# A change to a kernel

A Trainium2 kernel in raw Bass. Each change is traced through the code before it is run; then its result is given, and at the end why.

## The inputs

From the reference program:

~~~python
kernel_name = 'mk_seq_preln_d2_jaxref_r4_5a1958'
~~~

The reference program's inputs, by name, type and shape:

~~~text
L0_attn_x: float32 [2, 2048, 256]
L0_attn_Wq: float32 [256, 256]
L0_attn_Wk: float32 [256, 256]
L0_attn_Wv: float32 [256, 256]
L0_attn_Wa: float32 [256, 512]
L0_attn_Wg: float32 [256, 256]
L0_attn_Wo: float32 [256, 256]
L0_attn_gn_scale: float32 [256]
L0_attn_gn_bias: float32 [256]
L0_attn_ln1_scale: float32 [256]
L0_attn_ln1_bias: float32 [256]
L0_attn_W1: float32 [256, 1024]
L0_attn_b1: float32 [1024]
L0_attn_W2: float32 [1024, 256]
L0_attn_b2: float32 [256]
L0_attn_ln2_scale: float32 [256]
L0_attn_ln2_bias: float32 [256]
L0_ffn_gate_kernel: float32 [256, 64]
L0_ffn_w0: float32 [64, 256, 512]
L0_ffn_w1: float32 [64, 256, 512]
L0_ffn_wo: float32 [64, 512, 256]
L1_attn_norm_weight: float32 [256]
L1_attn_in_proj_w: float32 [1024, 256]
L1_attn_conv_w: float32 [512, 4]
L1_attn_conv_b: float32 [512]
L1_attn_x_proj_w: float32 [48, 512]
L1_attn_dt_proj_w: float32 [512, 16]
L1_attn_dt_proj_b: float32 [512]
L1_attn_A_log: float32 [512, 16]
L1_attn_D: float32 [512]
L1_attn_out_proj_w: float32 [256, 512]
L1_ffn_w_router: float32 [16, 256]
L1_ffn_gate_up_proj: float32 [16, 256, 1024]
L1_ffn_down_proj: float32 [16, 512, 256]
L1_ffn_w_gate: float32 [512, 256]
L1_ffn_w_up: float32 [512, 256]
L1_ffn_w_down: float32 [256, 512]
~~~

## The kernel

This version passes the check below. Parts that the changes do not touch are left out, as marked.

~~~python
import math
from contextlib import ExitStack
import concourse.bass as bass
from concourse import mybir
F32 = mybir.dt.float32
BF16 = mybir.dt.bfloat16
I32 = mybir.dt.int32
U32 = mybir.dt.uint32
ALU = mybir.AluOpType
ACT = mybir.ActivationFunctionType
AX = mybir.AxisListType
P = 128
T = 4096
D = 256
KD = D // P
BATCH = 2
BT = 512
NB = T // BT
SB = NB // BATCH
TPB = BT // P
# ... lines 21 to 23 left out
class Chain:
    def __init__(self, engine, sem, base=0):
        self.engine, self.sem, self.base, self.n = engine, sem, base, 0
    def mark(self, ins):
        self.n += 1
        ins.then_inc(self.sem, 1)
        return self.n
    def wait(self, n):
        self.engine.wait_ge(self.sem, self.base + n)
    def link(self, ins):
        self.wait(self.mark(ins))
def rsqrt(nc, chain, out, v, tmp):
    V = nc.vector
# ... lines 37 to 44 left out
    V = nc.vector
# ... lines 46 to 57 left out
NORM_STEPS = 2 * TPB + 1 + 2 + 3 * 4
class Memory:
    def __init__(self, nc, stack, tag):
        self.nc, self.stack, self.tag, self.sems = nc, stack, tag, []
    def sb(self, name, shape, dt=F32):
        return self.stack.enter_context(self.nc.sbuf_tensor(f"{self.tag}_{name}", shape, dt))
    def ps(self, name, shape, dt=F32):
        return self.stack.enter_context(self.nc.psum_tensor(f"{self.tag}_{name}", shape, dt))
# ... lines 66 to 74 left out
def gate_loop(nc, x_in, w_proj, XN, YS, SG, SUMS, ident, routes):
    TURN = 2.0 * math.pi * (1.0 - 2.0 ** -23)
    AR, AI_, K_, V_, Q_, G_ = range(6)
    SEQ = [(AR, 0), (AI_, 0), (AR, 1), (AI_, 1), (K_, 0), (V_, 0), (K_, 1), (V_, 1), (Q_, 0), (G_, 0), (Q_, 1), (G_, 1)]
    RING = 6
    slot = {fc: n for n, fc in enumerate(SEQ)}
    with ExitStack() as stack:
        m_ = Memory(nc, stack, "gl")
        W = m_.sb("w", [P, KD, 6 * D])
        XNB = m_.sb("xnb", [P, TPB, D])
        XT = m_.sb("xt", [P, KD, BT])
# ... lines 86 to 97 left out
        bank = [m_.ps(f"bank{i}", [P, BT]) for i in range(RING)]
# ... lines 99 to 106 left out
        with nc.Block() as block:
# ... lines 108 to 134 left out
            def _(pe):
# ... lines 136 to 139 left out
                def turn(i):
                    pe.wait_ge(s["xn_done"], i * TPB + TPB)
                    for j in range(TPB):
                        for c in range(KD):
                            mm = pe.transpose(pT[:, c, j * P:(j + 1) * P], XNB[:, j, c * P:(c + 1) * P], ident[:])
                    mm.then_inc(s["xt_raw"], 1)
                def project(i):
                    pe.wait_ge(s["xt_done"], i * KD + KD)
                    for n, (f, c) in enumerate(SEQ):
                        pe.wait_ge(bank_free[n % RING], i * 2 + (n // RING + 1))
                        for k in range(KD):
                            mm = pe.matmul(bank[n % RING][:], W[:, k, f * D + c * P:f * D + (c + 1) * P], XT[:, k],
# ... lines 152 to 159 left out
            def _(act):
                act.wait_ge(s["consts"], 3)
                A_ = nc.scalar.activation
# ... lines 163 to 168 left out
                def body(i, more):
# ... lines 170 to 181 left out
                    for c in range(KD):
                        act.wait_ge(s["m2_done"], i * KD + (c + 1))
                        A_(MAG[:, c], SQR[:, c], ACT.Sqrt).then_inc(s["mag_done"], 1)
# ... lines 185 to 187 left out
                    for c in range(KD):
                        act.wait_ge(s["t_done"], i * KD + (c + 1))
                        A_(PHI[:, c], TAN[:, c], ACT.Arctan).then_inc(s["atan_done"], 1)
                    for c in range(KD):
                        act.wait_ge(proj[Q_], i * KD + (c + 1))
                        A_(QS[:, c], bank_of(Q_, c), ACT.Copy).then_inc(free_of(Q_, c), 1)
                        act.wait_ge(proj[G_], i * KD + (c + 1))
                        A_((SG[:, c, i * BT:(i + 1) * BT] if isinstance(i, int) else SG[:, c, bass.ds(i * BT, BT)]), bank_of(G_, c), ACT.Silu).then_inc(free_of(G_, c), 1)
                    for c in range(KD):
                        act.wait_ge(s["turn_done"], i * KD + (c + 1))
                        A_(ABR[:, c], WR[:, c], ACT.Abs).then_inc(s["abs_done"], 1)
                        A_(SN[:, c], WR[:, c], ACT.Sin, scale=TURN)
                        act.wait_ge(s["abs_done"], i * KD + (c + 1))
                        A_(CS[:, c], ABR[:, c], ACT.Sin, scale=-TURN, bias=quarter[:]).then_inc(s["trig_done"], 1)
# ... lines 202 to 209 left out
            def _(dve):
                V = nc.vector
                pre = Chain(dve, s["pre"])
# ... lines 213 to 235 left out
                PER = 22 * KD
                def body(i, more):
# ... lines 238 to 264 left out
                    for c in range(KD):
# ... lines 266 to 269 left out
                        V.tensor_tensor_scan(UI[:, c], A[:, c], T2[:, c], c_u[:, c, 1:2], ALU.mult, ALU.add)\
                            .then_inc(s["u_done"], 1)
# ... lines 272 to 299 left out
def gate_ffn(nc, g, X, YS, SG, SUMS, ident):
    F = 4 * D
    FC = F // P
    with ExitStack() as stack:
        m_ = Memory(nc, stack, "gf")
# ... lines 305 to 310 left out
        AB = m_.sb("ab", [P, NB, KD, 2])
        Z = m_.sb("z", [P, KD, BT])
        XB = m_.sb("xb", [P, TPB, D])
        R, R2, X1N, X1, O2N = (m_.sb(n, [P, TPB, D]) for n in ("r", "r2", "x1n", "x1", "o2n"))
        XT, H = m_.sb("xt", [P, KD, BT]), m_.sb("h", [P, FC, BT])
# ... lines 316 to 320 left out
        s = {n: m_.sem(n) for n in ("gn_loaded", "wo_loaded", "loaded", "group_done", "st_done", "mean_done", "steps", "z_steps", "z_done", "wo_done",
# ... lines 322 to 325 left out
        with nc.Block() as block:
            @block.sync
            def _(sp):
# ... lines 329 to 333 left out
                for name in rows:
                    sp.dma_start(rows[name][:], g[name].partition_broadcast(P)).then_inc(s["loaded"], 16)
# ... lines 336 to 343 left out
            def _(pool):
# ... lines 345 to 352 left out
                pool.wait_ge(s["loaded"], LOADED)
# ... lines 354 to 377 left out
            def _(pe):
# ... lines 379 to 384 left out
                def wo(i):
                    pe.wait_ge(s["z_done"], i * KD + KD)
                    for j in range(TPB):
                        for k in range(KD):
                            mm = pe.matmul(pO[:, j], Z[:, k, j * P:(j + 1) * P], WO[:, k], start=(k == 0), stop=(k == KD - 1))
                        mm.then_inc(s["wo_done"], 1)
                def turn(i):
                    pe.wait_ge(s["x1_done"], i + 1)
                    for c in range(KD):
                        for j in range(TPB):
                            mm = pe.transpose(pTf[:, c, j * P:(j + 1) * P], X1[:, j, c * P:(c + 1) * P], ident[:])
                    mm.then_inc(s["xt_raw"], 1)
                def ffn(i):
                    pe.wait_ge(s["xt_done"], i * KD + KD)
                    for f in range(FC):
                        pe.wait_ge(s["h_free"], i * FC + (f + 1))
                        for k in range(KD):
                            mm = pe.matmul(pH[f % 2][:], W1[:, k, f * P:(f + 1) * P], XT[:, k], start=(k == 0), stop=(k == KD - 1))
                        mm.then_inc(s["h_ready"], 1)
                    pe.wait_ge(s["h_free"], i * FC + (FC + 2))
                    pe.wait_ge(s["o2n_done"], i * TPB + TPB)
                    for j in range(TPB):
                        for f in range(FC):
                            mm = pe.matmul(pW[:, j], H[:, f, j * P:(j + 1) * P], W2[:, f], start=(f == 0), stop=(f == FC - 1))
                        mm.then_inc(s["w2_done"], 1)
                pe.wait_ge(s["wo_loaded"], 16)
                wo(0)
                pe.wait_ge(s["loaded"], LOADED)
# ... lines 413 to 419 left out
            def _(act):
                act.wait_ge(s["loaded"], LOADED)
                def copy_xt(i):
                    act.wait_ge(s["xt_raw"], i + 1)
                    for c in range(KD):
                        nc.scalar.activation(XT[:, c], pTf[:, c], ACT.Copy).then_inc(s["xt_done"], 1)
# ... lines 426 to 436 left out
            def _(dve):
                V = nc.vector
                pre = Chain(dve, s["steps"])
# ... lines 440 to 451 left out
                pre.link(V.tensor_scalar(VAR[:], VAR[:], 1.0, 1e-6, ALU.mult, ALU.add))
                rsqrt(nc, pre, RS[:], VAR[:], TMP[:])
                gs = gns[:].unsqueeze(1).to_broadcast([P, BATCH, KD])
                gb = gnb[:].unsqueeze(1).to_broadcast([P, BATCH, KD])
                pre.link(V.tensor_tensor(RS[:], RS[:], gs, ALU.mult))
                pre.link(V.tensor_tensor(SQ[:], f_(0), RS[:], ALU.mult))
                pre.link(V.tensor_tensor(SQ[:], gb, SQ[:], ALU.subtract))
                for n, src in ((0, RS), (1, SQ)):
                    pre.link(V.tensor_copy(AB[:, :, :, n].rearrange("p (b s) c -> p b s c", b=BATCH),
                                           src[:].unsqueeze(2).to_broadcast([P, BATCH, SB, KD])))
                def z(i):
                    scale = lambda c, n: AB[:, bass.ds(i, 1), c, n] if not isinstance(i, int) else AB[:, i:i + 1, c, n]
                    for c in range(KD):
                        pre_z = V.tensor_scalar(Z[:, c], YS[:, c, bass.ds(i * BT, BT)], scale(c, 0), scale(c, 1), ALU.mult, ALU.add)
                        pre_z.then_inc(s["z_steps"], 1)
                        dve.wait_ge(s["z_steps"], i * KD + (c + 1))
                        V.tensor_tensor(Z[:, c], Z[:, c], SG[:, c, bass.ds(i * BT, BT)], ALU.mult).then_inc(s["z_done"], 1)
                def norm(i, base, psum, psum_done, residual, buf, out, out_done):
                    ch = Chain(dve, s["steps"], base)
# ... lines 471 to 479 left out
                PER = TPB + NORM_STEPS
# ... lines 481 to 487 left out
                n0 = pre.n
# ... lines 489 to 491 left out
                with dve.Fori(1, NB - 1) as i:
                    dve.wait_ge(s["x1_done"], i)
                    first(i, (i * 2 - 1) * PER + n0)
                    z(i + 1)
                    second(i - 1, (i * 2) * PER + n0)
                dve.wait_ge(s["x1_done"], NB - 1)
                first(NB - 1, (2 * NB - 3) * PER + n0)
                second(NB - 2, (2 * NB - 2) * PER + n0)
# ... lines 500 to 514 stand in the diff
        self.ys = out if self.direct else nc.dram_tensor(f"{tag}_ys", (T * k, D), F32).ap()
        self.listed = [m_.sem(f"listed{h}") for h in range(2)]
        self.fetched = m_.sem("fetched")
        self.rows_loaded, self.stored = [m_.sem(f"rows_loaded{n}") for n in range(8)], [m_.sem(f"stored{n}") for n in range(4)]
def route(nc, tag, X, gate, r, ident, shared=None):
    E, K = r.E, r.K
    FS = 512 // P
    with ExitStack() as stack:
        m_ = Memory(nc, stack, tag)
        G = m_.sb("gate", [P, KD, E])
        iota_i, iota = m_.sb("iota_i", [P, E], I32), m_.sb("iota", [P, E])
        part_i, part = m_.sb("part_i", [P, 1], I32), m_.sb("part", [P, 1])
        tri, ones = m_.sb("tri", [P, P], BF16), m_.sb("ones", [P, P], BF16)
        onef = m_.sb("onef", [P, E])
        entry = m_.sb("entry", [P, NT, K, 2], I32)
# ... lines 530 to 532 left out
        XN, XT = two("xn", [P, TPB, D]), two("xt", [P, KD, BT])
        SL = two("sl", [P, TPB, K], I32)
        V8, I8 = m_.sb("v8", [P, TPB, 8]), m_.sb("i8", [P, TPB, 8], U32)
        IDX, RK = m_.sb("idx", [P, TPB, K]), m_.sb("rk", [P, TPB, K])
# ... lines 537 to 542 left out
        LIST_I = m_.sb("list_i", [P, 1], I32)
        LST, LF = m_.sb("lst", [P, P, 2], I32), m_.sb("lf", [P, 2, P])
        pT = m_.ps("pT", [P, KD, BT])
        pL, pR = m_.ps("pL", [P, BT]), m_.ps("pR", [P, BT])
        pLt = pL[:, 0:TPB * E].rearrange("p (t e) -> p t e", e=E)
        pRt = pR[:, 0:(TPB + 1) * E].rearrange("p (t e) -> p t e", e=E)
        names = ["loaded", "consts", "pre", "steps", "pool_steps", "xn_done", "xw_done", "xt_raw", "xt_done", "logits_done",
                 "max_done", "index_done", "dif_done", "exp_done", "onehot_done", "rank_done", "slots_ready",
                 "owner_done", "owner_turned", "list_done", "list_turned", "split_done", "x_stored"]
        if shared:
            SW = [m_.sb(f"sw{n}", [P, KD, 512]) for n in range(2)]
            SD = m_.sb("sd", [P, FS, D])
            SIL, IN = m_.sb("sil", [P, 2, BT]), m_.sb("in", [P, FS, BT])
            pG, pU = m_.ps("pG", [P, 2, BT]), m_.ps("pU", [P, 2, BT])
            pS = pT[:].rearrange("p c (t d) -> p (c t) d", d=D)
# ... lines 558 to 562 left out
        def wait(engine, name, value):
            if value > 0:
                engine.wait_ge(s[name], value)
        with nc.Block() as block:
            @block.sync
            def _(sp):
                sp.dma_start(G[:], gate.rearrange("(k p) e -> p k e", p=P)).then_inc(s["loaded"], 16)
                if shared:
                    for dst, src in zip(SW, shared):
                        sp.dma_start(dst[:], src.rearrange("(k p) n -> p k n", p=P)).then_inc(s["loaded"], 16)
                    sp.dma_start(SD[:], shared[2].rearrange("(k p) n -> p k n", p=P)).then_inc(s["loaded"], 16)
                rows = r.rows[0:T].rearrange("(b t p) w -> b p t w", p=P, t=TPB)
                for b in range(NB):
                    sp.wait_ge(s["xw_done" if shared else "xn_done"], (b + 1) * TPB)
                    sp.dma_start(rows[b, :, :, 0:D], XN[b % 2][:]).then_inc(rows_stored[b % 2], 16)
                    if shared:
                        sp.wait_ge(s["shared_added"], b + 2)
                        sp.dma_start(rows[b, :, :, D:2 * D], X[:, b * TPB:(b + 1) * TPB]).then_inc(s["x_stored"], 16)
# ... lines 581 to 613 left out
            def _(pe):
                pe.wait_ge(s["consts"], 1)
                pe.wait_ge(s["loaded"], LOADED)
                if shared:
                    pe.sem_inc(s["shared_added"], 1)
                def turn(b):
# ... lines 620 to 623 left out
                    for c in range(KD):
                        for j in range(TPB):
                            mm = pe.transpose(pT[:, c, j * P:(j + 1) * P], XN[b % 2][:, j, c * P:(c + 1) * P], ident[:])
                    mm.then_inc(s["xt_raw"], 1)
                turn(0)
                for b in range(NB):
# ... lines 630 to 632 left out
                    for j in range(TPB):
                        for k in range(KD):
                            mm = pe.matmul(pLt[:, j], XT[b % 2][:, k, j * P:(j + 1) * P], G[:, k], start=(k == 0), stop=(k == KD - 1))
                    mm.then_inc(s["logits_done"], 1)
# ... lines 637 to 640 left out
                    if shared:
                        for f in range(FS):
                            if f >= 2:
                                pe.wait_ge(s["inner_done"], b * FS + (f - 1))
                            for w, out in zip(SW, (pG, pU)):
                                for k in range(KD):
                                    mm = pe.matmul(out[:, f % 2], w[:, k, f * P:(f + 1) * P], XT[b % 2][:, k], start=(k == 0), stop=(k == KD - 1))
                            mm.then_inc(s["gate_up"], 1)
                    pe.wait_ge(s["onehot_done"], b * TPB + TPB)
                    for j in range(TPB + 1):
                        pe.matmul(pRt[:, j], ident[:], COUNT[:], start=True, stop=False)
                        for q in range(j):
                            mm = pe.matmul(pRt[:, j], ones[:], OH[:, q], start=False, stop=(j == TPB and q == TPB - 1))
                        if j < TPB:
                            mm = pe.matmul(pRt[:, j], tri[:], OH[:, j], start=False, stop=True)
                    mm.then_inc(s["rank_done"], 1)
                    if shared:
# ... lines 658 to 660 left out
                        for j in range(TPB):
                            for f in range(FS):
                                mm = pe.matmul(pS[:, j], IN[:, f, j * P:(j + 1) * P], SD[:, f], start=(f == 0), stop=(f == FS - 1))
                        mm.then_inc(s["shared_done"], 1)
                pe.wait_ge(s["owner_done"], 1)
                pe.matmul(pL[0:1, 0:P], OWNER[:], ident[:], start=True, stop=True).then_inc(s["owner_turned"], 1)
                pe.wait_ge(s["split_done"], 2)
                for w in range(2):
                    mm = pe.transpose(pR[:, w * P:(w + 1) * P], LF[:, w], ident[:])
                mm.then_inc(s["list_turned"], 1)
            @block.scalar
            def _(act):
                def copy_xt(b):
                    act.wait_ge(s["xt_raw"], b + 1)
                    wait(act, "logits_done", b - 1)
                    for c in range(KD):
                        nc.scalar.activation(XT[b % 2][:, c], pT[:, c], ACT.Copy).then_inc(s["xt_done"], 1)
                copy_xt(0)
                for b in range(NB):
                    if b < NB - 1:
                        copy_xt(b + 1)
                    if shared:
                        for f in range(FS):
                            act.wait_ge(s["gate_up"], b * FS + (f + 1))
                            nc.scalar.activation(SIL[:, f % 2], pG[:, f % 2], ACT.Silu).then_inc(s["silu_done"], 1)
                        act.wait_ge(s["dif_done"], b + 1)
                        nc.scalar.activation(EX[:, b * TPB:(b + 1) * TPB], DIF[:, b * TPB:(b + 1) * TPB], ACT.Exp).then_inc(s["exp_done"], 1)
                if not shared:
                    act.wait_ge(s["dif_done"], NB)
                    nc.scalar.activation(EX[:], DIF[:], ACT.Exp).then_inc(s["exp_done"], 1)
            @block.vector
            def _(dve):
                V = nc.vector
                pre = Chain(dve, s["pre"])
# ... lines 695 to 707 left out
                def choose(b):
# ... lines 709 to 724 left out
                    for j in range(TPB):
                        out = OH[:, j] if K == 1 else OH0[:, j]
                        ins = V.tensor_scalar(out, iota[:], IDX[:, j, 0:1], None, ALU.is_equal)
                        if K == 1:
                            ins.then_inc(s["onehot_done"], 1)
# ... lines 730 to 736 left out
                def weigh(b):
                    a, e = b * TPB, (b + 1) * TPB
                    dve.wait_ge(s["exp_done"], b + 1)
# ... lines 740 to 745 left out
                def place(b):
# ... lines 747 to 784 left out
                if not shared:
                    dve.wait_ge(s["exp_done"], 1)
# ... lines 787 to 797 left out
                V.tensor_copy(r.place[:], pR[:, P:2 * P]).then_inc(s["list_done"], 1)
        m_.clear()
def expert_tiles(nc, tag, r, w_all, ident):
    BUF = 4
    FS = 512 // P
    N = r.tiles
    W = r.width
    TURN, AHEAD = 8, 6
    assert N % TURN == 0 and TURN % BUF == 0
    with ExitStack() as stack:
        m_ = Memory(nc, stack, tag)
# ... lines 809 to 812 left out
        WD = [w[:, 2 * KD * 512:].rearrange("p (f n) -> p f n", n=D) for w in WA]
        XR, Y = ring("xr", [P, W], TURN), ring("y", [P, D])
        XT, SIL, IN = ring("xt", [P, KD, P], 2), ring("sil", [P, FS, P], 2), ring("in", [P, FS, P], 2)
# ... lines 816 to 819 left out
        class Tile:
            def __init__(self, q, b):
                self.q, self.b, self.two, self.w = q, b, b % 2, b % BUF
                self.t = q * TURN + b
                self.use = q * (TURN // BUF) + b // BUF
# ... lines 825 to 828 left out
        def steps(engine, body):
# ... lines 830 to 836 left out
        with nc.Block() as block:
# ... lines 838 to 867 left out
            def _(pe):
                def turn(t):
                    pe.wait_ge(x_loaded[t.b], t.q * 16 + 16)
                    for k in range(KD):
                        mm = pe.transpose(pT[t.two][:, k * P:(k + 1) * P], XR[t.b][:, k * P:(k + 1) * P], ident[:])
                    mm.then_inc(s["xt_raw"], 1)
                def up(t):
                    pe.wait_ge(s["xt_done"], t.t + 1)
                    pe.wait_ge(w_loaded[t.w], t.use * 16 + 16)
                    for w, out, done in ((WG, pG, "gate_done"), (WU, pU, "up_done")):
                        for f in range(FS):
                            for k in range(KD):
                                mm = pe.matmul(out[t.two][:, f * P:(f + 1) * P], w[t.w][:, k, f * P:(f + 1) * P],
                                               XT[t.two][:, k], start=(k == 0), stop=(k == KD - 1))
                        mm.then_inc(s[done], 1)
                def down(t):
# ... lines 884 to 886 left out
                    for f in range(FS):
                        mm = pe.matmul(pY[t.two][:, 0:D], IN[t.two][:, f], WD[t.w][:, f], start=(f == 0), stop=(f == FS - 1))
                    mm.then_inc(s["down_done"], 1)
# ... lines 890 to 899 left out
            def _(act):
# ... lines 901 to 904 left out
                def step(t, first, last):
# ... lines 906 to 910 left out
                    nc.scalar.activation(SIL[t.two][:].rearrange("p f t -> p (f t)"), pG[t.two][:], ACT.Silu)\
                        .then_inc(s["silu_done"], 1)
                copy_xt(Tile(0, 0))
                steps(act, step)
            @block.vector
            def _(dve):
                def copy_y(t):
# ... lines 918 to 920 left out
                    if r.direct:
                        nc.vector.tensor_tensor(Y[t.w][:], XR[t.b][:, D:2 * D], pY[t.two][:, 0:D], ALU.add).then_inc(s["y_done"], 1)
                    else:
                        nc.vector.tensor_scalar(Y[t.w][:], pY[t.two][:, 0:D], 1.0, None, ALU.mult).then_inc(s["y_done"], 1)
# ... lines 925 to 933 left out
                steps(dve, step)
                copy_y(Tile(N // TURN - 1, TURN - 1))
        m_.clear()
def state_space(nc, g, X, r, ident):
    DI = 2 * D
    CI = DI // P
    N = 16
    TAPS = 4
    RING = 4
    GROUP = 4
    GROUPS = N // GROUP
    with ExitStack() as stack:
        m_ = Memory(nc, stack, "ss")
        WI, WO = m_.sb("wi", [P, KD, 2 * DI]), m_.sb("wo", [P, CI, D])
        WX, WT = m_.sb("wx", [P, CI, P]), m_.sb("wt", [N, DI])
        norm_w = m_.sb("norm_w", [P, KD])
        conv_w, conv_b, dt_b, skip = m_.sb("conv_w", [P, CI, TAPS]), m_.sb("conv_b", [P, CI]), m_.sb("dt_b", [P, CI]), m_.sb("skip", [P, CI])
        DECAY = m_.sb("decay", [P, CI, N])
        SEL = m_.sb("sel", [P, N], BF16)
        stats, mv = m_.sb("stats", [P, NT, 6]), m_.sb("mv", [P, NT, 2])
        rstd, tmp, var, rms, shift = (m_.sb(n, [P, NT]) for n in ("rstd", "tmp", "var", "rms", "shift"))
# ... lines 955 to 963 stand in the diff
        ROWS, BC2 = m_.sb("rows", [64, BT]), m_.sb("bc2", [P, BT], BF16)
        c_h = m_.sb("c_h", [P, N, CI])
        c_rows = nc.dram_tensor("ss_c_rows", (NB, N, BT), F32).ap()
# ... lines 967 to 974 stand in the diff
        c_loaded = [m_.sem(f"c_loaded{h}") for h in range(2)]
        starts_at = lambda b: b % SB == 0
        bank = lambda b, c: y[:, c] if b == 0 else Q[:]
        def wait(engine, name, value):
            if value > 0:
                engine.wait_ge(s[name], value)
        with nc.Block() as block:
            @block.sync
            def _(sp):
# ... lines 984 to 987 left out
                for dst, src in ((WI, g["in_w"]), (WO, g["out_w"]), (WX, g["xp_w"])):
                    sp.dma_start(dst[:], src.rearrange("(k p) n -> p k n", p=P)).then_inc(s["loaded"], 16)
                sp.dma_start(WT[:], g["dt_w"]).then_inc(s["loaded"], 16)
                for dst, name in ((DECAY, "A_log"), (conv_w, "conv_w")):
                    sp.dma_start(dst[:], g[name].rearrange("(c p) n -> p c n", p=P)).then_inc(s["loaded"], 16)
                for dst, name in ((norm_w, "norm_weight"), (conv_b, "conv_b"), (dt_b, "dt_b"), (skip, "skip")):
                    sp.dma_start(dst[:], g[name].rearrange("(c p) -> p c", p=P), allow_slow_non_contiguous=True)\
                        .then_inc(s["loaded"], 16)
                for b in range(1, NB):
                    fetch(b)
                def store_rows(b):
                    wait(sp, "bc1_done", b + 1)
# ... lines 1000 to 1018 left out
            def _(pool):
                pool.memset(SEL[:], 0.0).then_inc(s["sel_steps"], 1)
                for part in range(1, 4):
                    pool.wait_ge(s["sel_steps"], part)
                    pool.affine_select(out=SEL[:], in_=SEL[:], compare_op=ALU.not_equal, fill=1.0, base=-32 * part,
                                       pattern=[[-1, N]], channel_multiplier=1).then_inc(s["sel_steps"], 1)
                PER = 6
                def low_part(b, half):
# ... lines 1027 to 1029 left out
                    wait(pool, "exp_done", b + 1)
# ... lines 1031 to 1033 left out
                def step_size(b, half):
                    part = slice(2 * half, 2 * half + 2)
                    u, ln, x = DT[b % 2][:, part], LN1[:, part], XC[b % 2][:, part]
# ... lines 1037 to 1040 left out
                def gate(b):
                    wait(pool, "zs_done", b + 1)
                    for c in range(CI):
                        wait(pool, "skip_done", b * CI + (c + 1))
                        pool.tensor_tensor(DTX[b % 2][:, c], DTX[b % 2][:, c], ZS[:, c], ALU.mult).then_inc(s["yz_done"], 1)
                for b in range(NB):
                    prep, tail = b < NB - 1, b > 0
                    for n in range(N):
# ... lines 1049 to 1051 left out
                        if prep and not starts_at(b + 1):
                            pool.tensor_copy(c_h[:, n, :], h[:, :, BT - 1]).then_inc(s["carried"], 1)
                            wait(pool, "carried", (b - b // SB) * N + n + 1)
                        pool.wait_ge(c_loaded[q % 2], 16 * (q // 2 + 1))
                        pool.tensor_tensor(h[:], h[:], CS[q % 2][:, n % GROUP].unsqueeze(1).to_broadcast([P, CI, BT]), ALU.mult)\
# ... lines 1057 to 1059 left out
                        if prep and n in (10, 11):
                            low_part(b + 1, n - 10)
                        if prep and n in (12, 13):
# ... lines 1063 to 1065 left out
            def _(pe):
                pe.wait_ge(s["loaded"], LOADED)
                pe.wait_ge(s["sel_steps"], 4)
                def project(out, w, col, rhs, chunks):
                    for k in range(chunks):
                        mm = pe.matmul(out, w[:, k, col:col + P], rhs[:, k], start=(k == 0), stop=(k == chunks - 1))
                    return mm
                def turn(b, c):
                    if c == 0:
                        wait(pe, "h_done", b * TPB + TPB)
                        wait(pe, "z_done", (b - 1) * CI)
                    else:
                        wait(pe, "ht_done", b * KD + c)
                    for j in range(TPB):
                        mm = pe.transpose(Q[:, j * P:(j + 1) * P], HN[:, j, c * P:(c + 1) * P], ident[:])
                    mm.then_inc(s["t_raw"], 1)
                def x_part(b, c):
# ... lines 1083 to 1090 stand in the diff
                    elif b < NB - 1:
                        wait(pe, "u_done", (b + 2) * CI)
                    else:
# ... lines 1094 to 1100 stand in the diff
                def dt_proj(b, c):
                    if b == 0:
                        wait(pe, "bc1_done", 1)
                    elif c == 0:
                        wait(pe, "bc_done", b + 1)
                    else:
                        wait(pe, "u_done", b * CI + c)
                    pe.matmul(bank(b, c), WT[:, c * P:(c + 1) * P], ROWS[0:N, :], start=True, stop=True).then_inc(s["dt_raw"], 1)
                def spread(b, n):
                    wait(pe, "bc_done", b + 1)
# ... lines 1111 to 1113 left out
                def add_up(b, n):
                    wait(pe, "pr_done", b * N + n + 1)
                    if n == 0 and b == 0:
                        wait(pe, "u_done", CI)
                    elif n == 0:
                        wait(pe, "skip_done", b * CI)
                    for c in range(CI):
                        mm = pe.matmul(y[:, c], ident[:], H[n % RING][:, c], start=(n == 0), stop=(n == N - 1))
                    mm.then_inc(s["summed"], 1)
                def out_part(b, half):
# ... lines 1124 to 1130 stand in the diff
                        wait(pe, "out_done", b * 2 + 1)
                    for j in range(2):
                        t = (half * 2 + j) * P
                        for c in range(CI):
                            mm = pe.matmul(Q[:, j * D:(j + 1) * D], DTX[b % 2][:, c, t:t + P], WO[:, c], start=(c == 0), stop=(c == CI - 1))
                    mm.then_inc(s["out_raw"], 1)
                turn(0, 0)
# ... lines 1138 to 1144 stand in the diff
                spread(0, 0)
                for b in range(NB):
                    prep, tail = b < NB - 1, b > 0
                    for n in range(N):
                        if n < N - 1:
                            spread(b, n + 1)
                        elif prep:
                            spread(b + 1, 0)
                        if prep and n == 0:
                            turn(b + 1, 0)
                        if prep and n in (1, 2, 3, 4):
# ... lines 1156 to 1158 left out
                        if prep and n == 7:
                            x_proj(b + 1)
                        if prep and n in (8, 9):
                            dt_proj(b + 1, 2 * n - 16)
                        if n in (11, 12):
                            z_part(b, 2 * n - 22)
                        if n >= 2:
# ... lines 1166 to 1171 stand in the diff
                            dt_proj(b + 1, 2 * n - 15)
                        if n in (11, 12):
                            z_part(b, 2 * n - 21)
                add_up(NB - 1, N - 2)
                add_up(NB - 1, N - 1)
                out_part(NB - 1, 0)
                out_part(NB - 1, 1)
            @block.scalar
            def _(act):
# ... lines 1181 to 1186 stand in the diff
                    wait(act, "t_raw", b * KD)
                    wait(act, "dt_done", b * 2)
                    for j in range(TPB):
                        t = b * TPB + j
                        A_(HN[:, j], X[:, t], ACT.Identity, scale=rstd[:, t:t + 1], bias=shift[:, t:t + 1]).then_inc(s["h_done"], 1)
                def copy_ht(b, c):
                    wait(act, "t_raw", b * KD + (c + 1))
# ... lines 1194 to 1207 stand in the diff
                    A_(BC[b % 2][:], Q[:], ACT.Copy)
                    A_(ROWS[:], Q[0:64], ACT.Copy).then_inc(s["bc1_done"], 1)
                def copy_dt(b, c):
                    wait(act, "out_raw", b * 2 - 2)
                    wait(act, "dt_raw", b * CI + (c + 1))
                    q = bank(b, c)
                    A_(DTX[b % 2][:, c], q, ACT.Abs, bias=dt_b[:, c:c + 1])
                    A_(DT[b % 2][:, c], q, ACT.Relu, bias=dt_b[:, c:c + 1]).then_inc(s["u_done"], 1)
                def exponential(b):
                    wait(act, "u_done", b * CI + CI)
                    A_(DTX[b % 2][:], DTX[b % 2][:], ACT.Exp, scale=-1.0).then_inc(s["exp_done"], 1)
                def logarithm(b):
                    wait(act, "exp_done", b + 1)
                    wait(act, "dt_done", b * 2)
                    A_(LN1[:], DTX[b % 2][:], ACT.Ln, bias=1.0).then_inc(s["ln_done"], 1)
                def copy_z(b, c):
                    wait(act, "yz_done", b * CI)
                    wait(act, "z_raw", b * CI + (c + 1))
                    A_(ZS[:, c], Q[:], ACT.Copy).then_inc(s["z_done"], 1)
                def silu_z(b):
                    wait(act, "z_done", b * CI + CI)
                    A_(ZS[:], ZS[:], ACT.Silu).then_inc(s["zs_done"], 1)
                def decays(b, n):
                    wait(act, "dt_done", b * 2 + 2)
                    wait(act, "scanned", (b * N + n - 1) * 2)
                    for c in range(CI):
                        ins = A_(DA[n % 2][:, c], DT[b % 2][:, c], ACT.Exp, scale=DECAY[:, c, n:n + 1])
                    ins.then_inc(s["da_done"], 1)
                normalise(0)
                copy_ht(0, 0)
# ... lines 1238 to 1244 stand in the diff
                exponential(0)
                logarithm(0)
                wait(act, "added", (RING + 3) * TPB)
                decays(0, 0)
                for b in range(NB):
                    prep, tail = b < NB - 1, b > 0
                    for n in range(N):
                        if prep and n == 0:
# ... lines 1253 to 1260 stand in the diff
                            wait(act, "added", NB * TPB)
                        if n < N - 1:
                            decays(b, n + 1)
# ... lines 1264 to 1269 stand in the diff
                        if prep and n == 9:
                            exponential(b + 1)
                        if prep and n == 10:
                            logarithm(b + 1)
                        if n in (11, 12):
                            copy_z(b, 2 * n - 22)
                            copy_z(b, 2 * n - 21)
                        if n == 13:
                            silu_z(b)
                        if prep and n == N - 1:
                            decays(b + 1, 0)
            @block.vector
# ... lines 1282 to 1288 stand in the diff
                        t = b * TPB + j
                        V.scalar_tensor_tensor(X[:, t], Y[b][:, j, 0], r.weight[:, t, 0:1], X[:, t], ALU.mult, ALU.add)\
                            .then_inc(s["half_added"], 1)
                    for j in range(TPB):
                        t = b * TPB + j
                        wait(dve, "half_added", t + 1)
                        V.scalar_tensor_tensor(X[:, t], Y[b][:, j, 1], r.weight[:, t, 1:2], X[:, t], ALU.mult, ALU.add)\
                            .then_inc(s["added"], 1)
                def row_stats(first, count):
# ... lines 1298 to 1300 left out
                    norm_stats(nc, pre, lambda j: X[:, a + j], stats[:, a:b], mv[:, a:b], d, t, 1e-5, var=v)
                    pre.link(V.tensor_tensor(v, v, d, ALU.mult))
                    pre.link(V.tensor_tensor(v, v, d, ALU.mult))
                    rsqrt(nc, pre, q, v, t)
                    pre.link(V.tensor_tensor(q, q, v, ALU.mult))
                    pre.link(V.tensor_scalar(q, q, 1e-5, None, ALU.add))
                    pre.link(V.reciprocal(t, q))
                    pre.link(V.tensor_tensor(d, d, t, ALU.mult))
                    V.scalar_tensor_tensor(shift[:, a:b], mv[:, a:b, 0], -1.0, d, ALU.mult, ALU.mult).then_inc(s["stats_ready"], 1)
                def first_steps():
                    ch = Chain(dve, s["tail"])
                    for half in range(2):
                        part = slice(2 * half, 2 * half + 2)
                        e, u = DTX[0][:, part], DT[0][:, part]
                        wait(dve, "exp_done", 1)
                        ch.link(V.tensor_scalar(REST, e, 1.0, 1.0, ALU.add, ALU.subtract))
                        ch.link(V.tensor_tensor(REST, e, REST, ALU.subtract))
                        ch.link(V.tensor_tensor(u, u, REST, ALU.add))
                    for half in range(2):
                        part = slice(2 * half, 2 * half + 2)
                        u = DT[0][:, part]
                        wait(dve, "ln_done", 1)
# ... lines 1323 to 1341 stand in the diff
                    ch.link(V.tensor_scalar(BC2[:], Q[:], 1.0, None, ALU.mult))
                    V.tensor_scalar(bc[2 * 32:3 * 32], Q[2 * 32:3 * 32], 1.0, None, ALU.mult)
                    V.tensor_tensor(bc[3 * 32:], Q[3 * 32:], BC2[3 * 32:], ALU.subtract).then_inc(s["bc_done"], 1)
                def add_skip(b):
                    wait(dve, "summed", b * N + N)
                    for c in range(CI):
                        V.scalar_tensor_tensor(DTX[b % 2][:, c], XC[b % 2][:, c], skip[:, c:c + 1], y[:, c], ALU.mult, ALU.add)\
                            .then_inc(s["skip_done"], 1)
                def add_out(b, half):
                    wait(dve, "out_raw", b * 2 + (half + 1))
                    x = X[:, b * TPB + 2 * half:b * TPB + 2 * half + 2]
                    V.tensor_tensor(x, x, Q[:].rearrange("p (t d) -> p t d", d=D), ALU.add).then_inc(s["out_done"], 1)
                def half_step(b, n, half):
# ... lines 1355 to 1359 left out
                    V.tensor_tensor(DBU[:], DTX[b % 2][:, part], bB[:].unsqueeze(1).to_broadcast([P, 2, BT]), ALU.mult)\
# ... lines 1361 to 1364 left out
                    for c in (2 * half, 2 * half + 1):
                        first = 0.0 if starts_at(b) else c_h[:, n, c:c + 1]
                        ins = V.tensor_tensor_scan(H[n % RING][:, c], DA[n % 2][:, c], DBU[:, c % 2], first, ALU.mult, ALU.add)
                    ins.then_inc(s["scanned"], 1)
                add_experts(0)
                row_stats(0, 1)
                dve.wait_ge(s["loaded"], LOADED)
                dve.wait_ge(s["decay_done"], 1)
# ... lines 1373 to 1382 stand in the diff
                for b in range(NB):
                    prep, tail = b < NB - 1, b > 0
                    for n in range(N):
# ... lines 1386 to 1393 stand in the diff
                            split_bc(b + 1)
                        half_step(b, n, 1)
                add_skip(NB - 1)
                add_out(NB - 1, 0)
                add_out(NB - 1, 1)
        m_.clear()
def build(nc, g, out):
    with ExitStack() as stack:
# ... lines 1402 to 1408 stand in the diff
            SUMS = m_.sb("sums", [P, NB * KD * 4])
            gate_loop(nc, g["x"], g["w_proj"], X, YS, SG, SUMS, ident, (r0, r1))
            gate_ffn(nc, g, X, YS, SG, SUMS, ident)
        route(nc, "route0", X, g["router0"], r0, ident)
        expert_tiles(nc, "experts0", r0, g["w_all0"], ident)
        state_space(nc, g, X, r0, ident)
        route(nc, "route1", X, g["router1"], r1, ident, shared=(g["sh_gate"], g["sh_up"], g["sh_down"]))
        expert_tiles(nc, "experts1", r1, g["w_all1"], ident)
def mamba_layout(inputs):
# ... lines 1418 to 1420 left out
    return {"in_w": L("in_proj_w").T, "out_w": L("out_proj_w").T, "dt_w": L("dt_proj_w").T,
            "xp_w": np.concatenate([w[:16], w[:16], w[16:], w[16:], w[16:]]).T,
            "A_log": L("A_log"), "conv_w": L("conv_w"), "norm_weight": L("norm_weight"), "conv_b": L("conv_b"),
            "dt_b": L("dt_proj_b"), "skip": L("D")}
# ... lines 1425 to 1428 left out
def layout(inputs):
# ... lines 1430 to 1433 left out
    g["x"] = A("x").reshape(T, D)
# ... lines 1435 to 1446 left out
_OUTS = [((BATCH, T // BATCH, D), "float32")]
# ... lines 1448 to 1462 left out
~~~

## The check

Each version is built for the chip and then run in the instruction-level simulator with its race detector on. The run must end, and the outputs must be finite and agree with the reference within bounds. A version can fail by a data race, a semaphore race, a deadlock, NaN or inf, wrong values, a read of memory that it has not written, or a refusal by the build. The simulator fills memory that was never written with NaN and refuses most reads of bytes that still belong to an earlier tile.

## Change 1, to the kernel above

~~~diff
--- before.py
+++ after.py
@@ -500,15 +500,18 @@
                 second(NB - 1, (2 * NB - 1) * PER + n0)
         m_.clear()
 class Routing:
-    def __init__(self, nc, stack, tag, experts, k, width, out=None):
+    def __init__(self, nc, stack, tag, experts, k, width, out=None, before=None):
         m_ = Memory(nc, stack, tag)
         self.E, self.K, self.width = experts, k, width
         self.tiles = (T * k + experts * (P - 1)) // P
         self.tiles += -self.tiles % 4
         self.room = T // P
         self.weight = m_.sb("weight", [P, NT, k])
-        self.expert = m_.sb("expert", [1, P], I32)
-        self.token, self.place = m_.sb("token", [P, P], I32), m_.sb("place", [P, P], I32)
+        if before is None:
+            self.expert = m_.sb("expert", [1, P], I32)
+            self.token, self.place = m_.sb("token", [P, P], I32), m_.sb("place", [P, P], I32)
+        else:
+            self.expert, self.token, self.place = before.expert, before.token, before.place
         self.direct = out is not None
         self.lists = nc.dram_tensor(f"{tag}_lists", (experts * self.room + P, 2 * P), I32).ap()
         self.rows = nc.dram_tensor(f"{tag}_rows", (T + P, width), F32).ap()
@@ -955,9 +958,10 @@
         HN = m_.sb("hn", [P, TPB, D])
         REST = HN[:].rearrange("p (a t) d -> p a (t d)", a=2)
         XR = m_.sb("xr", [P, CI, TAPS - 1 + BT])
+        TAP = m_.sb("tap", [P, CI, TAPS, P])
         two = lambda name, shape, dt=F32: [m_.sb(f"{name}{b}", shape, dt) for b in range(2)]
         HT, XC, DT, DTX, BC = two("ht", [P, KD, BT]), two("xc", [P, CI, BT]), two("dt", [P, CI, BT]), two("dtx", [P, CI, BT]), two("bc", [P, BT], BF16)
-        ZS, LN1 = m_.sb("zs", [P, CI, BT]), m_.sb("ln1", [P, CI, BT])
+        ZS, LN1 = m_.sb("zs", [P, CI, BT]), XR[:, :, TAPS - 1:]
         DA, CS = two("da", [P, CI, BT]), two("cs", [P, GROUP, BT])
         H = [m_.sb(f"h{b}", [P, CI, BT]) for b in range(RING)]
         Y = [b[:].rearrange("p a t -> p (a t)").rearrange("p (j k d) -> p j k d", k=r.K, d=D) for b in H + CS + DA]
@@ -967,8 +971,8 @@
         y, DBU, bB = m_.ps("y", [P, CI, BT]), m_.ps("dbu", [P, 2, BT]), m_.ps("bB", [P, BT])
         Q = m_.ps("q", [P, BT])
         s = {n: m_.sem(n) for n in (
-            "loaded", "sel_steps", "decay_done", "pre", "stats_ready", "steps", "h_done", "t_raw", "ht_done", "x_raw", "x_done",
-            "z_raw", "z_done", "conv_done", "xc_done", "zs_done", "xp_raw", "bc1_done", "bc_done", "dt_raw", "u_done", "exp_done",
+            "loaded", "sel_steps", "decay_done", "pre", "stats_ready", "steps", "h_done", "t_raw", "ht_done", "x_raw",
+            "z_raw", "z_done", "taps_done", "conv_raw", "xc_done", "zs_done", "xp_raw", "bc1_done", "bc_done", "dt_raw", "u_done", "exp_done",
             "ln_done", "tail", "dt_done", "dtx_done", "spread", "da_done", "dbu_done", "scanned", "pr_done", "summed", "c_stored",
             "skip_done", "yz_done", "out_raw", "out_done", "half_added", "added", "carried", "xr_done")}
         fetched = [m_.sem(f"fetched{b}") for b in range(NB)]
@@ -1083,8 +1087,13 @@
                     if c == 0:
                         wait(pe, "ht_done", b * KD + KD)
                     elif b > 0:
-                        wait(pe, "conv_done", b * CI + c)
+                        wait(pe, "xc_done", b * CI + c)
                     project(bank(b, c), WI, c * P, HT[b % 2], KD).then_inc(s["x_raw"], 1)
+                def convolve(b, c):
+                    wait(pe, "xr_done", b * CI + (c + 1))
+                    for t in range(TAPS):
+                        mm = pe.matmul(bank(b, c), TAP[:, c, t], XR[:, c, t:t + BT], start=(t == 0), stop=(t == TAPS - 1))
+                    mm.then_inc(s["conv_raw"], 1)
                 def z_part(b, c):
                     if c > 0:
                         wait(pe, "z_done", b * CI + c)
@@ -1094,7 +1103,7 @@
                         wait(pe, "out_done", b * 2)
                     project(Q[:], WI, DI + c * P, HT[b % 2], KD).then_inc(s["z_raw"], 1)
                 def x_proj(b):
-                    wait(pe, "xc_done", b + 1)
+                    wait(pe, "xc_done", b * CI + CI)
                     if b > 1:
                         wait(pe, "out_done", (b - 1) * 2)
                     project(Q[:], WX, 0, XC[b % 2], CI).then_inc(s["xp_raw"], 1)
@@ -1124,7 +1133,7 @@
                     if half == 0:
                         wait(pe, "yz_done", b * CI + CI)
                         if b < NB - 2:
-                            wait(pe, "conv_done", (b + 3) * CI)
+                            wait(pe, "xc_done", (b + 3) * CI)
                         else:
                             wait(pe, "z_done", (b + 1) * CI)
                     else:
@@ -1138,7 +1147,9 @@
                 turn(0, 1)
                 for c in range(CI):
                     x_part(0, c)
-                wait(pe, "conv_done", CI)
+                wait(pe, "taps_done", 1)
+                for c in range(CI):
+                    convolve(0, c)
                 x_proj(0)
                 for c in range(CI):
                     dt_proj(0, c)
@@ -1166,6 +1177,8 @@
                             add_up(b, n - 2)
                         elif tail:
                             add_up(b - 1, n + N - 2)
+                        if prep and n in (1, 2, 3, 4):
+                            convolve(b + 1, n - 1)
                         if prep and n == 0:
                             turn(b + 1, 1)
                         if prep and n in (8, 9):
@@ -1181,6 +1194,10 @@
                 A_ = nc.scalar.activation
                 act.wait_ge(s["loaded"], LOADED)
                 A_(DECAY[:], DECAY[:], ACT.Exp).then_inc(s["decay_done"], 1)
+                for c in range(CI):
+                    for t in range(TAPS):
+                        tap = A_(TAP[:, c, t], ident[:], ACT.Copy, scale=conv_w[:, c, t:t + 1])
+                tap.then_inc(s["taps_done"], 1)
                 act.wait_ge(s["decay_done"], 2)
                 def normalise(b):
                     act.wait_ge(s["stats_ready"], 1 if b == 0 else 2)
@@ -1194,14 +1211,12 @@
                     A_(HT[b % 2][:, c], Q[:], ACT.Copy, scale=norm_w[:, c:c + 1]).then_inc(s["ht_done"], 1)
                 def copy_x(b, c):
                     wait(act, "x_raw", b * CI + (c + 1))
-                    q = bank(b, c)
-                    A_(XR[:, c, TAPS - 1:], q, ACT.Copy).then_inc(s["xr_done"], 1)
-                    wait(act, "xr_done", b * CI + (c + 1))
-                    A_(q, q, ACT.Identity, scale=conv_w[:, c, TAPS - 1:], bias=conv_b[:, c:c + 1]).then_inc(s["x_done"], 1)
-                def silu_x(b):
-                    wait(act, "conv_done", b * CI + CI)
-                    A_(XC[b % 2][:], XC[b % 2][:], ACT.Silu).then_inc(s["xc_done"], 1)
-                    A_(XR[:, :, 0:TAPS - 1], XR[:, :, BT:], ACT.Copy, scale=0.0 if starts_at(b + 1) else 1.0)
+                    A_(XR[:, c, TAPS - 1:], bank(b, c), ACT.Copy).then_inc(s["xr_done"], 1)
+                def silu_x(b, c):
+                    wait(act, "conv_raw", b * CI + (c + 1))
+                    wait(act, "skip_done", (b - 1) * CI)
+                    A_(XC[b % 2][:, c], bank(b, c), ACT.Silu, bias=conv_b[:, c:c + 1]).then_inc(s["xc_done"], 1)
+                    A_(XR[:, c, 0:TAPS - 1], XR[:, c, BT:], ACT.Copy, scale=0.0 if starts_at(b + 1) else 1.0)
                 def copy_bc(b):
                     wait(act, "xp_raw", b + 1)
                     wait(act, "c_stored", 16 * b)
@@ -1238,7 +1253,8 @@
                 copy_ht(0, 1)
                 for c in range(CI):
                     copy_x(0, c)
-                silu_x(0)
+                for c in range(CI):
+                    silu_x(0, c)
                 copy_bc(0)
                 for c in range(CI):
                     copy_dt(0, c)
@@ -1253,8 +1269,6 @@
                             normalise(b + 1)
                         if prep and n in (2, 3, 4, 5):
                             copy_x(b + 1, n - 2)
-                        if prep and n == 6:
-                            silu_x(b + 1)
                         if prep and n == 8:
                             copy_bc(b + 1)
                         if b == 0 and n == 0:
@@ -1264,6 +1278,8 @@
                         if prep and n == 0:
                             copy_ht(b + 1, 0)
                             copy_ht(b + 1, 1)
+                        if prep and n in (2, 3, 4, 5):
+                            silu_x(b + 1, n - 2)
                         if prep and n in (8, 9):
                             copy_dt(b + 1, 2 * n - 16)
                             copy_dt(b + 1, 2 * n - 15)
@@ -1282,7 +1298,7 @@
             def _(dve):
                 V = nc.vector
                 pre = Chain(dve, s["pre"])
-                pre.link(V.memset(XR[:], 0.0))
+                pre.link(V.memset(XR[:, :, 0:TAPS - 1], 0.0))
                 def add_experts(b):
                     dve.wait_ge(fetched[b], 16)
                     for j in range(TPB):
@@ -1323,19 +1339,9 @@
                         V.tensor_tensor(u, u, LN1[:, part], ALU.add).then_inc(s["dt_done"], 1)
                         wait(dve, "dt_done", half + 1)
                         V.tensor_tensor(DTX[0][:, part], u, XC[0][:, part], ALU.mult).then_inc(s["dtx_done"], 1)
-                PER = CI * (TAPS - 2) + 2
-                def convolve(b, c):
-                    ch = Chain(dve, s["steps"], b * PER + c * (TAPS - 2))
-                    wait(dve, "x_done", b * CI + (c + 1))
-                    for t in range(TPB - 1):
-                        q = bank(b, c)
-                        out = q if t < TAPS - 2 else XC[b % 2][:, c]
-                        ins = V.scalar_tensor_tensor(out, XR[:, c, t:t + BT], conv_w[:, c, t:t + 1], q, ALU.mult, ALU.add)
-                        if t < TAPS - 2:
-                            ch.link(ins)
-                    ins.then_inc(s["conv_done"], 1)
+                PER = 2
                 def split_bc(b):
-                    ch = Chain(dve, s["steps"], b * PER + CI * (TAPS - 2))
+                    ch = Chain(dve, s["steps"], b * PER)
                     wait(dve, "bc1_done", b + 1)
                     bc = BC[b % 2]
                     ch.link(V.tensor_tensor(Q[:], Q[:], bc[:], ALU.subtract))
@@ -1373,10 +1379,8 @@
                 V.tensor_scalar(DECAY[:], DECAY[:], -1.0, None, ALU.mult).then_inc(s["decay_done"], 1)
                 add_experts(1)
                 add_experts(2)
-                for c in range(CI):
-                    convolve(0, c)
-                    add_experts(c + 3)
-                add_experts(NB - 1)
+                for b in range(3, NB):
+                    add_experts(b)
                 split_bc(0)
                 row_stats(1, NB - 1)
                 first_steps()
@@ -1386,8 +1390,6 @@
                         half_step(b, n, 0)
                         if tail and n == 2:
                             add_skip(b - 1)
-                        if prep and n in (2, 3, 4, 5):
-                            convolve(b + 1, n - 2)
                         if tail and n in (6, 7):
                             add_out(b - 1, n - 6)
                         if prep and n == 8:
@@ -1402,7 +1404,8 @@
         m_ = Memory(nc, stack, "all")
         ident = m_.sb("ident", [P, P])
         X = m_.sb("x", [P, NT, D])
-        r0, r1 = Routing(nc, stack, "moe0", 64, 2, D), Routing(nc, stack, "moe1", 16, 1, 2 * D, out)
+        r0 = Routing(nc, stack, "moe0", 64, 2, D)
+        r1 = Routing(nc, stack, "moe1", 16, 1, 2 * D, out, before=r0)
         with ExitStack() as inner:
             m_ = Memory(nc, inner, "attn")
             YS, SG = m_.sb("ys", [P, KD, T]), m_.sb("sg", [P, KD, T])
~~~

### Trace

**Step 1. Hunks in order.**
- `Routing` gains `before`: r1 reuses r0's `expert`, `token` and `place`.
- `state_space` adds `TAP` [P, CI, TAPS, P]; `LN1` becomes `XR[:, :, TAPS - 1:]`.
- Semaphores: `x_done` and `conv_done` go; `taps_done` and `conv_raw` come.
- PE: `x_part` waits on `xc_done`; `convolve` is new; `x_proj` and `out_part` take new `xc_done` counts; `convolve` enters the prologue and n = 1..4.
- ACT: builds `TAP`; `copy_x` only copies; `silu_x` runs per chunk and reads PSUM.
- DVE: smaller memset, no convolve, `PER = 2`, plain `add_experts` loop.
- `build` passes `before=r0`.

**Step 2. Space.** `TAP` takes 4·4·128·4 = 8192 bytes per partition. The dropped `LN1` took 4·512·4 = 8192. Sharing the three index tiles saves three 512-byte allocations. SBUF does not grow. PSUM is untouched: y 4 banks, dbu 2, bB 1, Q 1.

**Step 3. Shared index tiles.** Can route1 overwrite indices still in use? `route(nc, "route1", ...)` follows `state_space`, whose DVE waits `fetched[b]` for each b. `experts0` precedes that. `r.place` is rewritten in full from `pR[:, P:2 * P]` before experts1 reads it. The semaphores, weight and DRAM tensors remain per route. Whether `gate_loop` touches the tiles through `routes` is in lines left out.

**Step 4. `TAP` values and legality.** `A_(TAP[:, c, t], ident[:], ACT.Copy, scale=conv_w[:, c, t:t + 1])` has the same per-partition scale form as `copy_ht`. Row p of the identity is scaled by conv_w[p], giving a diagonal. `conv_w` arrives before `act.wait_ge(s["loaded"], LOADED)`. The increment rides on the sixteenth write, and ACT is a strict FIFO. PE waits `taps_done` 1 before its first use. The operands are [128,128] stationary and [128,512] moving into one 2 KiB bank.

Numerically, the sum over t of w[t]·XR[t:t+512], then Silu with `conv_b`, equals the old identity-with-bias plus three taps. `start=(t == 0)` overwrites the projection left in the bank, so nothing old is added.

**Step 5. Prologue, b = 0.** Banks are y[:, 0..3]. PE issues four `x_part`, then `convolve(0, c)` waits `xr_done` c+1. ACT's `copy_x(0, c)` waits `x_raw` c+1 and increments `xr_done`. All four copies precede the silus, so no cycle forms. `silu_x(0, c)` waits `conv_raw` c+1, and its skip target is −4, hence no wait. `x_proj(0)` waits `xc_done` 4. `dt_proj(0, c)` rewrites y only after `bc1_done`, which follows x_proj.

Are XR's left three columns written before PE reads them? DVE's `pre.link(V.memset(XR[:, :, 0:TAPS - 1], 0.0))` precedes its second `decay_done`. ACT waits `decay_done` 2 before any `copy_x`, and PE waits `xr_done`. Columns 3..514 come from `copy_x`. All 515 are defined.

**Step 6. Steady loop, possible deadlock.** Take b = 1, B = 2. The x_part calls lie in lines left out; the old `copy_x` placement and their waits suggest n = 1..4.

At n = 1 PE does `add_up(0, 15)`, then `convolve(2, 0)` waits `xr_done` 9. This comes from ACT's `copy_x(2, 0)` at n = 2. Before it ACT needs `decays(1, 2)`, hence `scanned` (16+1)·2 = 34, the n = 0 half steps. Those use `spread(1, 0)`, already issued. The copy is reachable.

ACT then does `decays(1, 3)`, needing scanned 36, the n = 1 half steps; their spread was issued at PE n = 0. `silu_x(2, 0)` waits `conv_raw` 9 and `skip_done` 4. DVE's `add_skip(0)` is at n = 2 after `half_step(1, 2, 0)`, whose spread PE issued at n = 1. It needs `summed` 16, which `add_up(0, 15)` gives before the convolve. So the silu completes, `xc_done` becomes 9, and `x_part(2, 1)` waiting 2·4+1 = 9 proceeds.

At n = 4, `convolve(2, 3)` needs ACT n = 5's copy. Before it come `decays(1, 5)`, requiring n = 3 scans, and `silu_x(2, 2)`, requiring PE n = 3's convolve. Both are behind PE's position. The H ring: n = 4 reuses H[0], consumed by `add_up(1, 0)` at PE n = 2, ahead. The last trip b = 6, B = 7 has the same shape with `skip_done` 24, supplied by `add_skip(5)`. At b = 7 `prep` is false on both engines. No cycle is found.

**Step 7. Q ownership.** x_part writes Q, copy_x reads it (`xr_done`), convolve rewrites it, silu reads it (`xc_done`), then x_part c+1 follows. After c = 3 the count is (B+1)·4. `out_part(b', 0)` with b' = b−1 waits (b'+3)·4 = (B+1)·4. `x_proj(B)` waits B·4+4 and, for B > 1, `out_done`. PE and ACT never overlap on Q here; the bank-collision rule of the Trainium skill's PSUM page is respected by these completion increments.

**Step 8. LN1 inside XR.** Could logarithm overwrite XR before its readers? `logarithm(B)` waits `exp_done`, which descends from `u_done`, `dt_raw`, `bc1_done`, `xp_raw`, and so all `xc_done` and all `conv_raw`. PE has finished reading.

The carry `A_(XR[:, c, 0:TAPS - 1], XR[:, c, BT:], ...)` reads columns 512..514, which the logarithm later overwrites. The carry is issued at n ≤ 5 on ACT and logarithm at n = 10 on ACT, behind its wait for `exp_done`, an increment on an ACT instruction issued after the carry. LN1 starts at column 3, so the carried columns 0..2 survive. The carry's source came through `xr_done`, implied by the awaited `conv_raw`.

Opposite direction: `copy_x(B, c)` overwrites LN1 of block b. ACT earlier ran `decays(b, 0)`, which waits `dt_done` 2b+2. `first_steps` shows the increment on the add that reads LN1; the Pool counterpart is in lines left out, but the printed `logarithm` relies on the same counter. For b = 0, `decays(0, 0)` waits 2.

Next block's carried columns: the carry precedes `copy_x(B+1, c)` on ACT, whose `xr_done` PE awaits. At b = 3, `starts_at(4)` gives scale 0.0 on finite data, a clean zero.

**Step 9. XC reuse.** `silu_x(B, c)` overwrites XC[B % 2], last read by `add_skip(B-2)`. `skip_done` (B−1)·4 counts exactly that. The earlier reader x_proj(B−2) is long complete. The read in `first_steps` follows `ln_done`, an ACT increment after the silus.

**Step 10. Removed counters.** `split_bc` has two links: the subtract and the BC2 write. `PER = 2` and base b·2 agree. No printed wait on `x_done` or `conv_done` remains. The printed `xc_done` waits all use per-chunk counts. `add_experts` covers 0, 1, 2, 3..7, each once; ACT's `added` waits are still met.

**Step 11. Forecast.** No fault was found. The riskiest access is `copy_x` writing XR over LN1, closed by `wait(act, "dt_done", b * 2 + 2)` in `decays`; next is the XC overwrite, closed by the new `skip_done` wait. The residue is unseen lines in `gate_loop` and Pool. The version should pass.

Verdict before the run: it passes the check (chance of passing: 86 in 100).

### Result

The version passed the check. It also gave the right result on a Trainium2 chip.

## Why change 1 passed

A near version failed with a data race:

~~~text
RaceCondition: Single-core race (core 0)
WRITE(ss_xc0) without proper synchronization with prior op READ(ss_xc0) which is DVE instruction #2114, but this WRITE is only synchronized with DVE instructions through #2110.
[cut]
~~~

From that version to this one:

~~~diff
--- before.py
+++ after.py
@@ -501,5 +501,5 @@
         m_.clear()
 class Routing:
-    def __init__(self, nc, stack, tag, experts, k, width, out=None):
+    def __init__(self, nc, stack, tag, experts, k, width, out=None, before=None):
         m_ = Memory(nc, stack, tag)
         self.E, self.K, self.width = experts, k, width
@@ -508,6 +508,9 @@
         self.room = T // P
         self.weight = m_.sb("weight", [P, NT, k])
-        self.expert = m_.sb("expert", [1, P], I32)
-        self.token, self.place = m_.sb("token", [P, P], I32), m_.sb("place", [P, P], I32)
+        if before is None:
+            self.expert = m_.sb("expert", [1, P], I32)
+            self.token, self.place = m_.sb("token", [P, P], I32), m_.sb("place", [P, P], I32)
+        else:
+            self.expert, self.token, self.place = before.expert, before.token, before.place
         self.direct = out is not None
         self.lists = nc.dram_tensor(f"{tag}_lists", (experts * self.room + P, 2 * P), I32).ap()
@@ -1212,4 +1215,5 @@
                 def silu_x(b, c):
                     wait(act, "conv_raw", b * CI + (c + 1))
+                    wait(act, "skip_done", (b - 1) * CI)
                     A_(XC[b % 2][:, c], bank(b, c), ACT.Silu, bias=conv_b[:, c:c + 1]).then_inc(s["xc_done"], 1)
                     A_(XR[:, c, 0:TAPS - 1], XR[:, c, BT:], ACT.Copy, scale=0.0 if starts_at(b + 1) else 1.0)
@@ -1401,5 +1405,6 @@
         ident = m_.sb("ident", [P, P])
         X = m_.sb("x", [P, NT, D])
-        r0, r1 = Routing(nc, stack, "moe0", 64, 2, D), Routing(nc, stack, "moe1", 16, 1, 2 * D, out)
+        r0 = Routing(nc, stack, "moe0", 64, 2, D)
+        r1 = Routing(nc, stack, "moe1", 16, 1, 2 * D, out, before=r0)
         with ExitStack() as inner:
             m_ = Memory(nc, inner, "attn")
~~~

The easiest place to break was the new writer of `XC`. Before the change, the DVE `convolve` wrote `XC[b % 2][:, c]` on the queue that also ran `add_skip`, and `silu_x` waited on `conv_done`. Now ACT writes it straight from PSUM. In the printed lines, only `wait(act, "skip_done", (b - 1) * CI)` orders the first chunk's write, `c = 0`, behind `add_skip`'s read of the same buffer. The later chunks' `convolve` on PE also follows `add_up(b - 1, 0)`, which waits for the same `skip_done` count.

For block 2 that wait is 4, the four increments of `add_skip(0)`. Without it, the nearest printed tie before `silu_x(2, 0)` is `decays(1, 3)`, which waits `scanned` 36. That covers the half steps of n = 0 and 1, while `add_skip(0)` comes at n = 2 after `half_step(1, 2, 0)`.

The near version lacks the line; the other lines that differ let r1 share r0's index tiles and name no `ss_xc` tile. Its message names a WRITE of `ss_xc0` against the DVE READ #2114, synchronized only through #2110. The message does not name the writer, but `silu_x` is the only printed writer of `XC`, and `ss_xc0` is the buffer of the even blocks. The printed DVE readers are `first_steps` and `add_skip`, and the added wait counts `add_skip`. The rule, from the message, is that the write must be synchronized with the prior read. The wait cannot hang: PE issues `add_up(0, 15)`, which gives `summed` 16, before `convolve(2, 0)`.

The trace in hindsight. The forecast was right. Step 9 decided it: "`skip_done` (B−1)·4 counts exactly that" recounts correctly, since blocks 0 to B−2 give four increments each, and the near version's race shows the need. Step 6 settles that the same wait makes no cycle; its 9, 34, 4 and 24 hold. Step 3 left `gate_loop`'s use of the shared index tiles open, and Step 8 left Pool's `dt_done` increment unseen; the pass leaves no fault visible there. Step 6 also took the placement of `x_part` from left-out lines. Step 9 did not list Pool's `step_size`, which also names `XC[b % 2]`; its body is left out.

To carry over. When a change moves the writer of a reused buffer to another engine, list the buffer's earlier readers on the old writer's engine, and check that the new writer waits, directly or through another engine's wait, on a semaphore that shows the last of them done.
